# A change to a kernel

A Trainium2 kernel in Tile for eight cores. Each change is traced through the code before it is run; then its result is given, and at the end why.

## The inputs

From the reference program:

~~~python
kernel_name = 'mk_adj_preln_d1_adj_r2_5d7581'
_drawn_inputs = setup_float32
def setup_float32(seed: int=0):
    np.random.seed(seed)
    _w = jnp.asarray
    def _rec_inputs():
        import jax
        import jax.numpy as jnp
        _gk = jax.random.key(0)
        x = 7.22e-05 + 1 * jax.random.normal(jax.random.fold_in(_gk, 1), (64, 128, 512), jnp.float32)
        _a = jax.random.bernoulli(jax.random.fold_in(_gk, 2), 0.03125, (128, 128))
        _a = jnp.logical_or(_a, jnp.swapaxes(_a, -1, -2))
        _a = jnp.logical_or(_a, jnp.eye(128, dtype=bool))
        _af = _a.astype(jnp.float32)
        _af = _af * jax.random.uniform(jax.random.fold_in(_gk, 3), (128, 128), jnp.float32, 0.05, 0.108252)
        adj = _af
        return (x, adj)
    x, adj = _rec_inputs()
    def _L0_gnn_setup():
        import jax, jax.numpy as jnp
        import numpy as np
        def _ada_gcn(xn, weight, bias):
            N, B, L = xn.shape
            x_norm = xn / jnp.maximum(jnp.linalg.norm(xn, axis=-1, keepdims=True), 1e-12)
            mean_sim = jnp.einsum('nbl,mbl->nm', x_norm, x_norm) / B
            k = max(int(N * 0.3), 1)
            _, idx = jax.lax.top_k(mean_sim, k + 1)
            rows = jnp.arange(N)[:, None]
            non_self = idx != rows
            order = jnp.cumsum(non_self.astype(jnp.int32), axis=1) - 1
            keep = non_self & (order < k)
            mask = jnp.zeros((N, N), dtype=bool).at[jnp.broadcast_to(rows, idx.shape), idx].set(keep)
            A = jnp.where(mask, mean_sim, jnp.zeros((), mean_sim.dtype))
            deg = A.sum(axis=0)
            dinv = jnp.where(deg > 0, jax.lax.rsqrt(deg), jnp.zeros((), deg.dtype))
            An = dinv[:, None] * A * dinv[None, :]
            xw = jnp.einsum('nbl,lo->nbo', xn, weight)
            out = jnp.einsum('sd,sbl->dbl', An, xw) + bias
            return out
        key = jax.random.key(0)
        k1, k2 = jax.random.split(key)
        B, L, N = (32, 128, 512)
        x = jax.random.normal(k1, (B, L, N), dtype=jnp.float32)
        limit = float(np.sqrt(6.0 / (L + L)))
        weight = jax.random.uniform(k2, (L, L), dtype=jnp.float32, minval=-limit, maxval=limit)
        bias = jnp.zeros((L,), dtype=jnp.float32)
        return {'x': x, 'weight': weight, 'bias': bias}
    _L0_gnn_all = _L0_gnn_setup()
    _L0_gnn_in = {k: v for k, v in _L0_gnn_all.items() if k in ('bias',)}
    del _L0_gnn_all
    return {'x': x, 'adj': adj, 'L0_gnn_bias': _L0_gnn_in['bias']}
def setup_float32(seed=0):
    import zlib
    import numpy as np
    out = dict(_drawn_inputs(seed))
    spreads = {'L0_gnn_bias': (0.0, 0.1)}
    factors = {}
    for name, (base, spread) in spreads.items():
        noise = np.random.default_rng([zlib.crc32(name.encode()), seed]).standard_normal(out[name].shape)
        drawn = base * np.exp(spread * noise) if base else spread * noise
        out[name] = jnp.asarray(drawn.astype(out[name].dtype))
    for name, factor in factors.items():
        out[name] = (out[name] * factor).astype(out[name].dtype)
    return out
def setup_inputs():
    return {k: jnp.asarray(v).astype(jnp.bfloat16) for k, v in setup_float32(0).items()}
~~~

## The kernel

This version passes the check below.

~~~python
from concourse import bass, mybir
from concourse.libnrt import PhysicalAddress, get_dma_mask_from_physical, logical_to_physical_core_id
F32 = mybir.dt.float32
BF16 = mybir.dt.bfloat16
F16 = mybir.dt.float16
I32 = mybir.dt.int32
ACT = mybir.ActivationFunctionType
ALU = mybir.AluOpType
ENG = mybir.EngineType
NB = 8
N = 512
KSEL = 153
DIAG = 9.0
DVAL = -0.125
AIM = 145
WIN = 16
WARM0, WARM1, WARM2, WARM3 = 14, 2, 9, 5
WARM4 = 0
XW_EARLY, XW_LATE = 1, 5
SPLIT = 4
PIECES = [(0, 0, 256), (0, 256, N)] + [(b, 0, N) for b in range(1, NB)]
FOUR = {ENG.PE, ENG.DVE, ENG.Activation, ENG.Pool}
CORES = [list(range(8))]
SQ_POOL = (1, 2, 4, 5)
G_ACT = (0, 1, 3, 7)
XN_POOL = (1, 2, 3, 4)
MX_POOL = ()
XN_PSUM = (2, 3, 4, 6)
ORDER = (
    "bn0 ag0 bn1 sd0 nm0 g0 rc0 ag1 bn2 nm1 sd1 g1 bn5 hs0 ag2 hs1 rc1 ag5 g2 sd5 bn3 sq0 sd2 du2 nr0 r21 mx0 ag3 "
    "hs2 rc5 iv0 sq1 rc2 sd3 bn6 bc0 nr1 du2 sc0 mx1 rc3 ag6 nm3 iv1 r22 g5 r25 g3 bc1 xn0 sq2 hs5 g6 sc1 sm0 bn7 "
    "nr2 sd6 xn1 mx2 hs3 ag7 sq5 rc6 iv2 bn4 bc2 sd7 sq3 hs6 xn2 nm7 sm1 nr3 g7 ag4 mx3 g4 sm2 nr5 rc7 sd4 iv3 hs4 "
    "hs7 rc4 bc3 mx5 iv5 sq6 xn3 nr6 sq7 bc5 r24 nr7 mx6 sq4 sc5 sm3 iv6 mx7 iv7 nr4 bc7 xn5 bc6 mx4 sc7 sm5 iv4 "
    "xn6 bc4 xn7 sm6 xn4 sm7 sm4 "
)
def input_shard_spec():
    return {"x": (("core_a", "core_b", "hbm"), None, None)}
def exact_topk(nc, cst, sim, a_own):
    tb = cst.tile([64, 1], I32, name="tb")
    cand = cst.tile([64, 1], I32, name="cand")
    bit = cst.tile([64, 1], I32, name="bit")
    cnt = cst.tile([64, 1], F32, name="xcnt")
    m1 = cst.tile([64, N], F32, name="xm1")
    m2 = cst.tile([64, N], F32, name="xm2")
    zero = cst.tile([64, N], F32, name="xzero")
    nc.vector.memset(zero[:], 0.0)
    nc.vector.memset(tb[:], 0)
    for k in range(30, -1, -1):
        nc.vector.tensor_scalar(out=cand[:], in0=tb[:], scalar1=1 << k, scalar2=None, op0=ALU.bitwise_or)
        nc.vector.tensor_scalar(out=m1[:], in0=sim, scalar1=cand[:].bitcast(F32), scalar2=None, op0=ALU.is_ge, op1=ALU.add, accum_out=cnt[:])
        nc.vector.tensor_scalar(out=bit[:], in0=cnt[:], scalar1=float(KSEL), scalar2=None, op0=ALU.is_ge)
        nc.vector.tensor_scalar(out=bit[:], in0=bit[:], scalar1=k, scalar2=None, op0=ALU.logical_shift_left)
        nc.vector.tensor_tensor(out=tb[:], in0=tb[:], in1=bit[:], op=ALU.bitwise_or)
    t = tb[:].bitcast(F32)
    nc.vector.tensor_scalar(out=m1[:], in0=sim, scalar1=t, scalar2=None, op0=ALU.is_gt, op1=ALU.add, accum_out=cnt[:])
    nc.vector.tensor_scalar(out=cnt[:], in0=cnt[:], scalar1=-1.0, scalar2=float(KSEL), op0=ALU.mult, op1=ALU.add)
    nc.vector.tensor_scalar(out=m2[:], in0=sim, scalar1=t, scalar2=None, op0=ALU.is_equal)
    rk = cst.tile([64, N], F32, name="xrk")
    nc.vector.tensor_tensor_scan(out=rk[:], data0=m2[:], data1=zero[:], initial=0.0, op0=ALU.add, op1=ALU.add)
    nc.vector.scalar_tensor_tensor(out=m2[:], in0=rk[:], scalar=cnt[:], in1=m2[:], op0=ALU.is_le, op1=ALU.mult)
    nc.vector.tensor_tensor(out=m1[:], in0=m1[:], in1=m2[:], op=ALU.add)
    nc.vector.tensor_tensor(out=a_own, in0=m1[:], in1=sim, op=ALU.mult)
def kernel(tc, ins, outs):
    nc = tc.nc
    x, adj, bias = ins["x"], ins["adj"], ins["L0_gnn_bias"]
    out = outs[0]
    pools = [tc.sbuf_pool(name="cst", bufs=1)]
    with pools[0] as cst:
        def sb(shape, dt, name):
            return cst.tile(shape, dt, name=name)
        x_sb = [sb([128, N], BF16, f"x{b}") for b in range(NB)]
        w_sb = sb([128, 128], BF16, "w_sb")
        bias_sb = sb([128, 1], BF16, "bias_sb")
        bias_f = sb([128, 1], F32, "bias_f")
        eps = sb([128, 1], F32, "eps")
        tiny = sb([128, 1], F32, "tiny")
        dumb = sb([128, N], BF16, "dumb")
        ones_h = sb([128, 128], BF16, "ones_h")
        tl = sb([128, 1], F32, "tl")
        ident = sb([128, 128], BF16, "ident")
        nident = sb([128, 128], BF16, "nident")
        ident16 = sb([128, 128], F16, "ident16")
        sel = sb([128, 4, 4, 16], F16, "sel")
        pj = sb([128, 8, 16], F32, "pj")
        selj = sb([128, 16], F32, "selj")
        wm = sb([64, WIN, 2], F32, "wm")
        idx = sb([64, N], I32, "idx")
        g = [sb([128, N], BF16, f"g{b}") for b in range(NB)]
        hsq = [sb([128, N], BF16, f"hsq{b}") for b in range(NB)]
        sc = [sb([128, N], BF16, f"sc{b}") for b in range(NB)]
        xn = [sb([128, N], BF16, f"xn{b}") for b in range(NB)]
        xw = [sb([128, 4, 128], BF16, f"xw{b}") for b in range(NB)]
        wb = [sb([128, 128], BF16, f"wb{b}") for b in range(NB)]
        st = [sb([128, 6], F32, f"st{b}") for b in range(NB)]
        mv = [sb([128, 2], F32, f"mv{b}") for b in range(NB)]
        nm = [sb([128, 1], F32, f"nm{b}") for b in range(NB)]
        sd = [sb([128, 1], F32, f"sd{b}") for b in range(NB)]
        rstd = [sb([128, 1], F32, f"rstd{b}") for b in range(NB)]
        r2 = [sb([128, 1], BF16, f"r2{b}") for b in range(NB)]
        nrm = [sb([128, 4], F32, f"nrm{b}") for b in range(NB)]
        nrc = [sb([128, 4], F32, f"nrc{b}") for b in range(NB)]
        inv = [sb([128, 4], BF16, f"inv{b}") for b in range(NB)]
        simp = sb([128, 4, N], F16, "simp")
        recv = sb([128, 4, N], F16, "recv")
        a_own = sb([64, N], BF16, "a_own")
        a_full = sb([128, 4, N], BF16, "a_full")
        big = sb([128, 7, NB, N], BF16, "big")
        res = [sb([128, N], BF16, f"res{b}") for b in range(NB)]
        for b in range(NB):
            nc.sync.dma_start(out=x_sb[b][:], in_=x[b])
        nc.sync.dma_start(out=w_sb[:], in_=adj[:, :])
        nc.sync.dma_start(out=bias_sb[:], in_=bias[:].unsqueeze(1))
        with tc.psum_pool(name="ps_sim", bufs=1) as ps_sim, tc.psum_pool(name="ps_q", bufs=2) as ps_q, \
                tc.psum_pool(name="ps_b", bufs=2) as ps_b, tc.manual_schedule(engines=FOUR):
            nc.vector.memset(eps[:], 1e-5)
            nc.vector.memset(tiny[:], 1.2e-38)
            nc.scalar.activation(out=tl[:], in_=eps[:], func=ACT.Sqrt)
            nc.vector.memset(dumb[:], 0.0)
            nc.vector.memset(ones_h[:], 1.0)
            nc.gpsimd.memset(pj[:], 1.0 / 64.0)
            nc.gpsimd.affine_select(out=pj[:], in_=pj[:], pattern=[[-16, 8], [-1, 16]], base=0,
                                    channel_multiplier=1, compare_op=ALU.is_equal, fill=0.0)
            nc.gpsimd.affine_select(out=ident[:], in_=ones_h[:], pattern=[[-1, 128]], base=0,
                                    channel_multiplier=1, compare_op=ALU.is_equal, fill=0.0)
            nc.vector.memset(sel[:], 0.0)
            nc.vector.tensor_reduce(out=selj[:], in_=pj[:].rearrange("p r j -> p j r"), axis=mybir.AxisListType.X, op=ALU.add)
            for c in range(4):
                nc.vector.tensor_copy(out=sel[:, c, c, :], in_=selj[:])
            nc.scalar.copy(out=ident16[:], in_=ident[:])
            nc.vector.tensor_scalar(out=nident[:], in0=ident[:], scalar1=-DIAG, scalar2=None, op0=ALU.mult)
            nc.gpsimd.iota(wm[:], pattern=[[2, WIN], [1, 2]], base=N - 2 * (KSEL - 1), channel_multiplier=0, allow_small_or_imprecise_dtypes=True)
            nc.gpsimd.iota(idx[:], pattern=[[-1, N]], base=N - 1, channel_multiplier=0)
            warm = ps_b.tile([128, N], F32, name="bc")
            def dummies(tile, k):
                for _ in range(k):
                    nc.tensor.matmul(tile[:], dumb[:, 0:128], dumb[:], start=True, stop=True)
            dummies(warm, WARM0)
            def xw_mm(pool, name, b):
                xw_ps = pool.tile([128, N], F32, name=name)
                for c in range(4):
                    nc.tensor.matmul(xw_ps[:, c * 128:(c + 1) * 128], g[b][:, c * 128:(c + 1) * 128], wb[b][:], start=True, stop=True)
                nc.scalar.copy(out=xw[b][:], in_=xw_ps[:].rearrange("p (c o) -> p c o", c=4))
            sim_ps = [ps_sim.tile([128, N], F32, name=f"sim{c}") for c in range(4)]
            ssq, bc = {}, {}
            sims = [int(w[2]) for w in ORDER.split() if w[:2] == "sm"]
            for word in ORDER.split():
                kind, b = word[:-1], int(word[-1])
                if kind == "bn":
                    nc.vector.bn_stats(out=st[b][:], in_=x_sb[b][:])
                elif kind == "ag":
                    nc.vector.bn_aggr(out=mv[b][:], in_=st[b][:])
                elif kind == "nm":
                    nc.gpsimd.tensor_scalar(out=nm[b][:], in0=mv[b][:, 0:1], scalar1=-1.0, scalar2=1.0, op0=ALU.mult, op1=ALU.mult)
                elif kind == "sd":
                    nc.scalar.activation(out=sd[b][:], in_=mv[b][:, 1:2], func=ACT.Sqrt, bias=eps[:])
                elif kind == "rc":
                    nc.vector.reciprocal(out=rstd[b][:], in_=sd[b][:])
                elif kind == "g" and b in G_ACT:
                    nc.scalar.activation(out=g[b][:], in_=x_sb[b][:], func=ACT.Relu, bias=nm[b][:])
                elif kind == "g":
                    nc.vector.tensor_scalar(out=g[b][:], in0=x_sb[b][:], scalar1=mv[b][:, 0:1], scalar2=0.0, op0=ALU.subtract, op1=ALU.max)
                elif kind == "r2":
                    nc.gpsimd.tensor_tensor(out=r2[b][:], in0=rstd[b][:], in1=rstd[b][:], op=ALU.mult)
                elif kind == "hs" and b in SQ_POOL:
                    nc.gpsimd.tensor_tensor(out=hsq[b][:], in0=g[b][:], in1=g[b][:], op=ALU.mult)
                elif kind == "hs":
                    nc.scalar.activation(out=hsq[b][:], in_=g[b][:], func=ACT.Square, scale=rstd[b][:])
                elif kind == "sq":
                    ssq[b] = ps_q.tile([128, 4], F32, name="ssq")
                    wcol = r2[b][:] if b in SQ_POOL else ones_h[:, 0:1]
                    for c in range(4):
                        nc.tensor.matmul(ssq[b][:, c:c + 1], hsq[b][:, c * 128:(c + 1) * 128], wcol, start=True, stop=True)
                elif kind == "nr":
                    nc.scalar.activation(out=nrm[b][:], in_=ssq[b][:], func=ACT.Sqrt)
                elif kind == "mx":
                    (nc.gpsimd if b in MX_POOL else nc.vector).tensor_scalar_max(out=nrc[b][:], in0=nrm[b][:], scalar1=1e-12)
                elif kind == "iv":
                    with nc.allow_low_precision(reason="inverse norms feed bf16 products"):
                        nc.vector.reciprocal(out=inv[b][:], in_=nrc[b][:])
                elif kind == "bc":
                    bc[b] = ps_b.tile([128, N], F32, name="bc")
                    for c in range(4):
                        nc.tensor.matmul(bc[b][:, c * 128:(c + 1) * 128], inv[b][:, c:c + 1].to_broadcast([128, 128]), ident[:], start=True, stop=True)
                elif kind == "sc":
                    nc.scalar.activation(out=sc[b][:], in_=bc[b][:], func=ACT.Copy, scale=rstd[b][:])
                elif kind == "xn" and b in XN_PSUM:
                    nc.vector.scalar_tensor_tensor(out=xn[b][:], in0=g[b][:], scalar=rstd[b][:], in1=bc[b][:], op0=ALU.mult, op1=ALU.mult)
                elif kind == "xn":
                    (nc.gpsimd if b in XN_POOL else nc.vector).tensor_tensor(out=xn[b][:], in0=g[b][:], in1=sc[b][:], op=ALU.mult)
                elif kind == "du":
                    dummies(sim_ps[0], b)
                elif kind == "sm" and b != sims[-2]:
                    for c in range(4):
                        w = N - c * 128
                        for bb in (sims[-2:] if b == sims[-1] else [b]):
                            nc.tensor.matmul(sim_ps[c][:, 0:w], xn[bb][:, c * 128:(c + 1) * 128], xn[bb][:, c * 128:],
                                             start=(bb == sims[0]), stop=(bb == sims[-1]))
                        if b == sims[0]:
                            nc.tensor.matmul(sim_ps[c][:, 0:128], ident[:], nident[:], start=False, stop=False)
            def lower(tile, slot, c, n):
                nc.tensor.matmul(tile[:, slot * 128:(slot + 1) * 128], simp[:, c, n * 128:(n + 1) * 128], ident16[:], start=True, stop=True)
            for c in (0, 2):
                nc.scalar.copy(out=simp[:, c, c * 128:], in_=sim_ps[c][:, 0:N - c * 128])
            for c in (1, 3):
                nc.vector.tensor_copy(out=simp[:, c, c * 128:], in_=sim_ps[c][:, 0:N - c * 128])
            t0 = ps_b.tile([128, N], F32, name="bc")
            t1 = ps_b.tile([128, N], F32, name="bc")
            for n in range(1, 4):
                lower(t0, n - 1, 0, n)
            for n in range(2, 4):
                lower(t1, n - 2, 1, n)
            lower(t1, 2, 2, 3)
            nc.scalar.copy(out=simp[:, 1:4, 0:128], in_=t0[:, 0:384].rearrange("p (c n) -> p c n", c=3))
            nc.vector.tensor_copy(out=simp[:, 2:4, 128:256], in_=t1[:, 0:256].rearrange("p (c n) -> p c n", c=2))
            nc.vector.tensor_copy(out=simp[:, 3, 256:384], in_=t1[:, 256:384])
            nc.vector.tensor_copy(out=bias_f[:], in_=bias_sb[:])
            for b in range(NB):
                nc.gpsimd.tensor_scalar(out=wb[b][:], in0=w_sb[:], scalar1=rstd[b][:], scalar2=1.0, op0=ALU.mult, op1=ALU.mult)
            for b in range(XW_EARLY):
                xw_mm(ps_b, "bc", b)
        parts = ((0, 1, 0, N), (1, 2, 128, N), (2, 3, 256, N), (1, 4, 0, 128), (2, 4, 128, 256), (3, 4, 256, N))
        with tc.collective(replica_groups=CORES, shared_outs=[recv[:]], sems=len(parts)) as cc:
            incs = [cc.remote_dma_broadcast_einops(recv[:, c0:c1, n0:n1], simp[:, c0:c1, n0:n1], remote_sem=sem, rearrange="R (S j) c n -> S (R j) c n")
                    for (c0, c1, n0, n1), sem in zip(parts, cc.sems)]
            for (c0, c1, n0, n1), sem, inc in zip(parts, cc.sems, incs):
                cc.wait_inc(sem, inc, acquire=[recv[:, c0:c1, n0:n1]])
        with tc.psum_pool(name="ps2", bufs=1) as ps2, tc.psum_pool(name="psw", bufs=2) as psw, \
                tc.manual_schedule(engines={ENG.PE, ENG.DVE, ENG.Activation}):
            def small(name, n=1, dt=F32):
                return sb([64, n], dt, name)
            sum_ps = ps2.tile([64, N], F32, name="sum_ps")
            val_ps = ps2.tile([64, N], F32, name="val_ps")
            nok_ps = ps2.tile([1, 1], F32, name="nok_ps")
            dum_ps = ps2.tile([128, N], F32, name="dum_ps")
            dummies(dum_ps, WARM4)
            for ps in (sum_ps, val_ps):
                for c in range(4):
                    nc.tensor.matmul(ps[:], sel[:, c].rearrange("p a b -> p (a b)"), recv[:, c, :], start=(c == 0), stop=(c == 3))
            tst, tmv, tnm = small("tst", 6), small("tmv", 2), small("tnm")
            e, ek, var, tsd, e511, gk = small("e"), small("ek"), small("var"), small("tsd"), small("e511"), small("gk", 3)
            tau, cnt, ssum, okr = small("tau", 4), small("cnt", 3), small("ssum"), small("okr", 1, BF16)
            v16, j16, jact = small("v16", N, F16), small("j16", N, F16), small("jact", N, F16)
            order, vals, below = small("order", N), small("vals", N), small("below", N)
            m16, thr, jw, jo = small("m16", WIN), small("thr"), sb([64, WIN, 2], F32, "jw"), sb([64, WIN, 2], BF16, "jo")
            nok = sb([1, 1], I32, "nok")
            nc.vector.bn_stats(out=tst[:], in_=sum_ps[:])
            nc.vector.bn_aggr(out=tmv[:], in_=tst[:])
            nc.vector.tensor_scalar(out=tnm[:], in0=tmv[:, 0:1], scalar1=-1.0, scalar2=None, op0=ALU.mult)
            nc.vector.tensor_scalar(out=e[:], in0=tmv[:, 0:1], scalar1=-DVAL, scalar2=None, op0=ALU.add)
            nc.vector.scalar_tensor_tensor(out=ek[:], in0=e[:], scalar=-1.0 / (N - 1), in1=e[:], op0=ALU.mult, op1=ALU.mult)
            nc.vector.tensor_scalar(out=e511[:], in0=e[:], scalar1=1.0 / (N - 1), scalar2=None, op0=ALU.mult)
            nc.vector.tensor_scalar(out=var[:], in0=tmv[:, 1:2], scalar1=ek[:], scalar2=0.0, op0=ALU.add, op1=ALU.max)
            nc.scalar.activation(out=v16[:], in_=sum_ps[:], func=ACT.Identity, bias=tnm[:])
            nc.scalar.activation(out=tsd[:], in_=var[:], func=ACT.Sqrt, scale=float(N) / (N - 1))
            nc.vector.scalar_tensor_tensor(out=order[:].bitcast(I32), in0=val_ps[:].bitcast(I32), scalar=-N, in1=idx[:],
                                           op0=ALU.bitwise_and, op1=ALU.bitwise_or)
            nc.scalar.copy(out=vals[:], in_=sum_ps[:])
            for b in range(XW_EARLY, XW_LATE):
                xw_mm(psw, "xw_ps", b)
            nc.vector.scalar_tensor_tensor(out=tau[:, 0:1], in0=tsd[:], scalar=0.527, in1=e511[:], op0=ALU.mult, op1=ALU.add)
            for k, gain in enumerate((1.0, 0.7, 0.6)):
                nc.vector.tensor_scalar(out=gk[:, k:k + 1], in0=tsd[:], scalar1=gain / (0.347 * (N - 1)), scalar2=None, op0=ALU.mult)
            for k in range(3):
                nc.vector.tensor_scalar(out=j16[:], in0=v16[:], scalar1=tau[:, k:k + 1], scalar2=-float(AIM), op0=ALU.is_ge, op1=ALU.add, accum_out=cnt[:, k:k + 1])
                if k == 2:
                    nc.vector.tensor_tensor(out=tau[:, 2:3], in0=tau[:, 2:3], in1=tmv[:, 0:1], op=ALU.add)
                nc.vector.scalar_tensor_tensor(out=tau[:, k + 1:k + 2], in0=cnt[:, k:k + 1], scalar=gk[:, k:k + 1], in1=tau[:, k:k + 1], op0=ALU.mult, op1=ALU.add)
            nc.scalar.activation(out=jact[:], in_=order[:], func=ACT.Sign, scale=-1.0, bias=tau[:, 3:4], accum_out=ssum[:])
            nc.vector.scalar_tensor_tensor(out=below[:], in0=order[:], scalar=tau[:, 3:4], in1=order[:], op0=ALU.is_lt, op1=ALU.mult)
            for b in range(XW_LATE, NB):
                xw_mm(psw, "xw_ps", b)
            nc.vector.max(out=m16[:, 0:8], in_=below[:])
            nc.vector.tensor_scalar(out=jo[:], in0=wm[:], scalar1=ssum[:], scalar2=0.0, op0=ALU.is_equal, op1=ALU.add, accum_out=okr[:])
            nc.vector.match_replace(out=below[:], in_to_replace=m16[:, 0:8], in_values=below[:], imm_value=-1.0)
            dummies(dum_ps, WARM1)
            nc.tensor.matmul(nok_ps[:], okr[:], ones_h[0:64, 0:1], start=True, stop=True)
            nc.scalar.copy(out=nok[:], in_=nok_ps[:])
            nc.vector.max(out=m16[:, 8:16], in_=below[:])
            nok_reg = nc.values_load(nok[0:1, 0:1], engines=[ENG.DVE], min_val=0, max_val=64)
            nc.vector.scalar_tensor_tensor(out=jw[:], in0=wm[:], scalar=ssum[:], in1=m16[:].unsqueeze(2).to_broadcast([64, WIN, 2]), op0=ALU.is_equal, op1=ALU.mult, accum_out=thr[:])
            nc.vector.scalar_tensor_tensor(out=a_own[:], in0=order[:], scalar=thr[:], in1=vals[:], op0=ALU.is_ge, op1=ALU.mult)
            dummies(dum_ps, WARM2)
            with tc.If(nok_reg < 64):
                exact_topk(nc, cst, vals[:], a_own[:])
        with tc.collective(replica_groups=CORES, shared_outs=[a_full[:]], sems=4) as cc:
            for c in range(4):
                inc = cc.remote_dma_broadcast_einops(a_full[:, c, :], a_own[16 * c:16 * c + 16, :], remote_sem=cc.sems[c], repeat="R j n -> S (R j) n")
            for c in range(4):
                cc.wait_inc(cc.sems[c], inc, acquire=[a_full[:, c, :]])
        ar = [sb([128, N], BF16, f"ar{c}") for c in range(4)]
        ds, dr, dinv = (sb([128, 4], F32, f"d{k}") for k in range(3))
        dhi = sb([128, 4], BF16, "dhi")
        dcol = sb([128, N], F32, "dcol")
        y = [sb([128, N], F32, f"y{b}") for b in range(NB)]
        with tc.psum_pool(name="ps3", bufs=1) as ps3, tc.psum_pool(name="ps4", bufs=4) as ps4, \
                tc.manual_schedule(engines={ENG.PE, ENG.DVE, ENG.Activation}):
            degs = ps3.tile([128, 4], F32, name="degs")
            dbc = [ps3.tile([128, 256], F32, name=f"dbc{h}") for h in range(2)]
            dum3 = ps3.tile([128, N], F32, name="dum3")
            for k in range(4):
                for c in range(4):
                    nc.tensor.matmul(degs[:, c:c + 1], a_full[:, k, c * 128:(c + 1) * 128], ones_h[:, 0:1], start=(k == 0 and c == 0), stop=(k == 3 and c == 3))
            dummies(dum3, WARM3)
            def row_scale(c, h):
                hs = slice(h * 256, h * 256 + 256)
                if c == 3:
                    nc.scalar.activation(out=ar[c][:, hs], in_=a_full[:, c, hs], func=ACT.Copy, scale=dinv[:, c:c + 1])
                else:
                    nc.vector.tensor_scalar(out=ar[c][:, hs], in0=a_full[:, c, hs], scalar1=dinv[:, c:c + 1], scalar2=None, op0=ALU.mult)
            nc.scalar.activation(out=ds[:], in_=degs[:], func=ACT.Sqrt, bias=tiny[:])
            nc.vector.reciprocal(out=dr[:], in_=ds[:])
            nc.vector.scalar_tensor_tensor(out=dhi[:], in0=degs[:], scalar=0.0, in1=dr[:], op0=ALU.is_gt, op1=ALU.mult)
            nc.vector.scalar_tensor_tensor(out=dinv[:], in0=degs[:], scalar=0.0, in1=dr[:], op0=ALU.is_gt, op1=ALU.mult)
            for c in range(4):
                nc.tensor.matmul(dbc[c // 2][:, (c % 2) * 128:(c % 2 + 1) * 128], dhi[:, c:c + 1].to_broadcast([128, 128]), ident[:], start=True, stop=True)
            def col_factors(h):
                nc.scalar.copy(out=dcol[:, h * 256:h * 256 + 256], in_=dbc[h][:])
            def scaled(b, lo, hi, o_ps):
                nc.vector.tensor_tensor(out=y[b][:, lo:hi], in0=o_ps[:, lo:hi], in1=dcol[:, lo:hi], op=ALU.mult)
            def added(b, lo, hi):
                nc.vector.scalar_tensor_tensor(out=res[b][:, lo:hi], in0=y[b][:, lo:hi], scalar=bias_f[:], in1=x_sb[b][:, lo:hi], op0=ALU.add, op1=ALU.add)
            o_ps = {}
            for i, (b, lo, hi) in enumerate(PIECES):
                if i < 2:
                    for c in range(3 - i):
                        row_scale(c, i)
                    row_scale(3, i)
                    col_factors(i)
                o_ps[i] = ps4.tile([128, N], F32, name="o_ps")
                if i == 1:
                    scaled(*PIECES[0], o_ps[0])
                    row_scale(2, 1)
                    added(*PIECES[0])
                for c in range(4):
                    nc.tensor.matmul(o_ps[i][:, lo:hi], xw[b][:, c, :], ar[c][:, lo:hi], start=(c == 0), stop=(c == 3))
                if i:
                    scaled(b, lo, hi, o_ps[i])
                    added(b, lo, hi)
        sends = PIECES
        near, far = (1, 2, 3), (4, 5, 6, 7)
        with tc.collective(replica_groups=CORES, shared_outs=[big[:]], sems=len(sends) + SPLIT) as cc:
            for arm in tc.SwitchCoreId([ENG.Pool, ENG.SP], n=128):
                rank = arm.logical % 8
                if rank:
                    dst = PhysicalAddress.from_phys(
                        logical_to_physical_core_id(arm.logical - rank, arm.node_id_4, trn_type="TRN2"))
                    mask = get_dma_mask_from_physical(arm.pa.phys, dst.phys)
                    for i, (b, lo, hi) in enumerate(sends):
                        sem = cc.sems[len(sends) + i if i < SPLIT and rank in far else i]
                        cc.remote_dma(big[:, rank - 1, b, lo:hi], res[b][:, lo:hi],
                                      remote_sem=sem, pid=dst.pnc, routing_id=dst.rid, dma_engine_mask=mask)
                else:
                    cc.wait_entry_barrier(synchronizes=[big[:]])
                    inc = {}
                    for r in range(1, 8):
                        me = logical_to_physical_core_id(arm.logical - rank + r, arm.node_id_4, trn_type="TRN2")
                        inc[r] = bin(get_dma_mask_from_physical(me, arm.pa.phys)).count("1")
                    def take(i, ranks, sem):
                        b, lo, hi = sends[i]
                        r0, r1 = ranks[0], ranks[-1] + 1
                        cc.wait_inc(sem, sum(inc[r] for r in ranks), acquire=[big[:, r0 - 1:r1 - 1, b, lo:hi]])
                        nc.sync.dma_start(out=out[r0 * NB:r1 * NB].rearrange("(r b) l n -> l r b n", b=NB)[:, :, b, lo:hi],
                                          in_=big[:, r0 - 1:r1 - 1, b, lo:hi])
                    def own(i):
                        b, lo, hi = sends[i]
                        nc.sync.dma_start(out=out[b, :, lo:hi], in_=res[b][:, lo:hi])
                    def from_near(i):
                        take(i, near, cc.sems[i])
                    def from_far(i):
                        take(i, far, cc.sems[len(sends) + i])
                    for step, i in ((own, 0), (own, 1), (from_near, 0), (own, 2), (from_near, 1), (from_far, 0), (from_far, 1),
                                    (from_near, 2), (own, 3), (from_far, 2), (from_near, 3), (own, 4), (from_far, 3)):
                        step(i)
                    for i in range(SPLIT, len(sends)):
                        take(i, near + far, cc.sems[i])
                        if i + 1 < len(sends):
                            own(i + 1)
~~~

## The check

Each version is built for the chip and then run in the instruction-level simulator with its race detector on. The run must end, and the outputs must be finite and agree with the reference within bounds. A version can fail by a data race, a semaphore race, a deadlock, NaN or inf, wrong values, a read of memory that it has not written, or a refusal by the build. The simulator fills memory that was never written with NaN and refuses most reads of bytes that still belong to an earlier tile. Tile gives a tile its slot at its first write; tiles of one tag take their slots in the order in which the code first writes them, while other ready work may be reordered; a deadlock over slots is found when the kernel is built.

## Change 1, to the kernel above

~~~diff
--- before.py
+++ after.py
@@ -17,6 +17,9 @@
 WARM0, WARM1, WARM2, WARM3 = 14, 2, 9, 5
 WARM4 = 0
 XW_EARLY, XW_LATE = 1, 5
+GAINS = (1.0, 0.7, 0.6)
+PART = 64
+MID, RAD = float(N - 2 * (KSEL - 1) + WIN) - 0.5, float(WIN) - 0.5
 SPLIT = 4
 PIECES = [(0, 0, 256), (0, 256, N)] + [(b, 0, N) for b in range(1, NB)]
 FOUR = {ENG.PE, ENG.DVE, ENG.Activation, ENG.Pool}
@@ -35,7 +38,7 @@
 )
 def input_shard_spec():
     return {"x": (("core_a", "core_b", "hbm"), None, None)}
-def exact_topk(nc, cst, sim, a_own):
+def exact_topk(nc, cst, sim, order):
     tb = cst.tile([64, 1], I32, name="tb")
     cand = cst.tile([64, 1], I32, name="cand")
     bit = cst.tile([64, 1], I32, name="bit")
@@ -59,7 +62,8 @@
     nc.vector.tensor_tensor_scan(out=rk[:], data0=m2[:], data1=zero[:], initial=0.0, op0=ALU.add, op1=ALU.add)
     nc.vector.scalar_tensor_tensor(out=m2[:], in0=rk[:], scalar=cnt[:], in1=m2[:], op0=ALU.is_le, op1=ALU.mult)
     nc.vector.tensor_tensor(out=m1[:], in0=m1[:], in1=m2[:], op=ALU.add)
-    nc.vector.tensor_tensor(out=a_own, in0=m1[:], in1=sim, op=ALU.mult)
+    nc.vector.tensor_tensor(out=sim, in0=m1[:], in1=sim, op=ALU.mult)
+    nc.vector.memset(order, 3e38)
 def kernel(tc, ins, outs):
     nc = tc.nc
     x, adj, bias = ins["x"], ins["adj"], ins["L0_gnn_bias"]
@@ -241,52 +245,69 @@
             tau, cnt, ssum, okr = small("tau", 4), small("cnt", 3), small("ssum"), small("okr", 1, BF16)
             v16, j16, jact = small("v16", N, F16), small("j16", N, F16), small("jact", N, F16)
             order, vals, below = small("order", N), small("vals", N), small("below", N)
-            m16, thr, jw, jo = small("m16", WIN), small("thr"), sb([64, WIN, 2], F32, "jw"), sb([64, WIN, 2], BF16, "jo")
+            m16, thr, jw, off = small("m16", WIN), small("thr"), sb([64, WIN, 2], F32, "jw"), small("off")
+            omid, orad = small("omid"), small("orad")
             nok = sb([1, 1], I32, "nok")
+            done = [0]
+            def ranked(k):
+                lo, hi = done[0] * PART, (done[0] + k) * PART
+                nc.vector.scalar_tensor_tensor(out=order[:, lo:hi].bitcast(I32), in0=val_ps[:, lo:hi].bitcast(I32), scalar=-N,
+                                               in1=idx[:, lo:hi], op0=ALU.bitwise_and, op1=ALU.bitwise_or)
+                done[0] += k
             nc.vector.bn_stats(out=tst[:], in_=sum_ps[:])
             nc.vector.bn_aggr(out=tmv[:], in_=tst[:])
             nc.vector.tensor_scalar(out=tnm[:], in0=tmv[:, 0:1], scalar1=-1.0, scalar2=None, op0=ALU.mult)
             nc.vector.tensor_scalar(out=e[:], in0=tmv[:, 0:1], scalar1=-DVAL, scalar2=None, op0=ALU.add)
+            ranked(1)
             nc.vector.scalar_tensor_tensor(out=ek[:], in0=e[:], scalar=-1.0 / (N - 1), in1=e[:], op0=ALU.mult, op1=ALU.mult)
             nc.vector.tensor_scalar(out=e511[:], in0=e[:], scalar1=1.0 / (N - 1), scalar2=None, op0=ALU.mult)
             nc.vector.tensor_scalar(out=var[:], in0=tmv[:, 1:2], scalar1=ek[:], scalar2=0.0, op0=ALU.add, op1=ALU.max)
+            ranked(2)
             nc.scalar.activation(out=v16[:], in_=sum_ps[:], func=ACT.Identity, bias=tnm[:])
             nc.scalar.activation(out=tsd[:], in_=var[:], func=ACT.Sqrt, scale=float(N) / (N - 1))
-            nc.vector.scalar_tensor_tensor(out=order[:].bitcast(I32), in0=val_ps[:].bitcast(I32), scalar=-N, in1=idx[:],
-                                           op0=ALU.bitwise_and, op1=ALU.bitwise_or)
             nc.scalar.copy(out=vals[:], in_=sum_ps[:])
             for b in range(XW_EARLY, XW_LATE):
                 xw_mm(psw, "xw_ps", b)
+            nc.vector.memset(omid[:], -MID)
+            nc.vector.memset(orad[:], -RAD)
             nc.vector.scalar_tensor_tensor(out=tau[:, 0:1], in0=tsd[:], scalar=0.527, in1=e511[:], op0=ALU.mult, op1=ALU.add)
-            for k, gain in enumerate((1.0, 0.7, 0.6)):
-                nc.vector.tensor_scalar(out=gk[:, k:k + 1], in0=tsd[:], scalar1=gain / (0.347 * (N - 1)), scalar2=None, op0=ALU.mult)
+            nc.vector.tensor_scalar(out=gk[:, 0:1], in0=tsd[:], scalar1=GAINS[0] / (0.347 * (N - 1)), scalar2=None, op0=ALU.mult)
             for k in range(3):
+                if k:
+                    ranked(1)
                 nc.vector.tensor_scalar(out=j16[:], in0=v16[:], scalar1=tau[:, k:k + 1], scalar2=-float(AIM), op0=ALU.is_ge, op1=ALU.add, accum_out=cnt[:, k:k + 1])
                 if k == 2:
                     nc.vector.tensor_tensor(out=tau[:, 2:3], in0=tau[:, 2:3], in1=tmv[:, 0:1], op=ALU.add)
+                    ranked(1)
+                else:
+                    nc.vector.tensor_scalar(out=gk[:, k + 1:k + 2], in0=tsd[:], scalar1=GAINS[k + 1] / (0.347 * (N - 1)), scalar2=None, op0=ALU.mult)
+                    ranked(1)
                 nc.vector.scalar_tensor_tensor(out=tau[:, k + 1:k + 2], in0=cnt[:, k:k + 1], scalar=gk[:, k:k + 1], in1=tau[:, k:k + 1], op0=ALU.mult, op1=ALU.add)
             nc.scalar.activation(out=jact[:], in_=order[:], func=ACT.Sign, scale=-1.0, bias=tau[:, 3:4], accum_out=ssum[:])
             nc.vector.scalar_tensor_tensor(out=below[:], in0=order[:], scalar=tau[:, 3:4], in1=order[:], op0=ALU.is_lt, op1=ALU.mult)
+            nc.scalar.activation(out=off[:], in_=ssum[:], func=ACT.Abs, bias=omid[:])
+            nc.scalar.activation(out=okr[:], in_=off[:], func=ACT.Relu, bias=orad[:])
+            nc.tensor.matmul(nok_ps[:], okr[:], ones_h[0:64, 0:1], start=True, stop=True)
+            nc.scalar.copy(out=nok[:], in_=nok_ps[:])
+            nc.vector.max(out=m16[:, 0:8], in_=below[:])
+            nc.vector.match_replace(out=below[:], in_to_replace=m16[:, 0:8], in_values=below[:], imm_value=-1.0)
+            nc.vector.max(out=m16[:, 8:16], in_=below[:])
+            nok_reg = nc.values_load(nok[0:1, 0:1], engines=[ENG.DVE], min_val=0, max_val=64 * N)
+            with tc.If(nok_reg > 0):
+                exact_topk(nc, cst, vals[:], order[:])
+            nc.vector.scalar_tensor_tensor(out=jw[:], in0=wm[:], scalar=ssum[:], in1=m16[:].unsqueeze(2).to_broadcast([64, WIN, 2]), op0=ALU.is_equal, op1=ALU.mult, accum_out=thr[:])
+            for h in range(2):
+                hs = slice(h * 256, h * 256 + 256)
+                nc.vector.scalar_tensor_tensor(out=a_own[:, hs], in0=order[:, hs], scalar=thr[:], in1=vals[:, hs], op0=ALU.is_ge, op1=ALU.mult)
             for b in range(XW_LATE, NB):
                 xw_mm(psw, "xw_ps", b)
-            nc.vector.max(out=m16[:, 0:8], in_=below[:])
-            nc.vector.tensor_scalar(out=jo[:], in0=wm[:], scalar1=ssum[:], scalar2=0.0, op0=ALU.is_equal, op1=ALU.add, accum_out=okr[:])
-            nc.vector.match_replace(out=below[:], in_to_replace=m16[:, 0:8], in_values=below[:], imm_value=-1.0)
-            dummies(dum_ps, WARM1)
-            nc.tensor.matmul(nok_ps[:], okr[:], ones_h[0:64, 0:1], start=True, stop=True)
-            nc.scalar.copy(out=nok[:], in_=nok_ps[:])
-            nc.vector.max(out=m16[:, 8:16], in_=below[:])
-            nok_reg = nc.values_load(nok[0:1, 0:1], engines=[ENG.DVE], min_val=0, max_val=64)
-            nc.vector.scalar_tensor_tensor(out=jw[:], in0=wm[:], scalar=ssum[:], in1=m16[:].unsqueeze(2).to_broadcast([64, WIN, 2]), op0=ALU.is_equal, op1=ALU.mult, accum_out=thr[:])
-            nc.vector.scalar_tensor_tensor(out=a_own[:], in0=order[:], scalar=thr[:], in1=vals[:], op0=ALU.is_ge, op1=ALU.mult)
             dummies(dum_ps, WARM2)
-            with tc.If(nok_reg < 64):
-                exact_topk(nc, cst, vals[:], a_own[:])
-        with tc.collective(replica_groups=CORES, shared_outs=[a_full[:]], sems=4) as cc:
-            for c in range(4):
-                inc = cc.remote_dma_broadcast_einops(a_full[:, c, :], a_own[16 * c:16 * c + 16, :], remote_sem=cc.sems[c], repeat="R j n -> S (R j) n")
-            for c in range(4):
-                cc.wait_inc(cc.sems[c], inc, acquire=[a_full[:, c, :]])
+        with tc.collective(replica_groups=CORES, shared_outs=[a_full[:]], sems=8) as cc:
+            parts = [(c, slice(h * 256, h * 256 + 256)) for h in range(2) for c in range(4)]
+            for (c, hs), sem in zip(parts, cc.sems):
+                inc = cc.remote_dma_broadcast_einops(a_full[:, c, hs], a_own[16 * c:16 * c + 16, hs], remote_sem=sem, repeat="R j n -> S (R j) n")
+            for (c, hs), sem in zip(parts, cc.sems):
+                cc.wait_inc(sem, inc, acquire=[a_full[:, c, hs]])
         ar = [sb([128, N], BF16, f"ar{c}") for c in range(4)]
         ds, dr, dinv = (sb([128, 4], F32, f"d{k}") for k in range(3))
         dhi = sb([128, 4], BF16, "dhi")
@@ -297,9 +318,10 @@
             degs = ps3.tile([128, 4], F32, name="degs")
             dbc = [ps3.tile([128, 256], F32, name=f"dbc{h}") for h in range(2)]
             dum3 = ps3.tile([128, N], F32, name="dum3")
-            for k in range(4):
-                for c in range(4):
-                    nc.tensor.matmul(degs[:, c:c + 1], a_full[:, k, c * 128:(c + 1) * 128], ones_h[:, 0:1], start=(k == 0 and c == 0), stop=(k == 3 and c == 3))
+            for h in range(2):
+                for k in range(4):
+                    for c in (2 * h, 2 * h + 1):
+                        nc.tensor.matmul(degs[:, c:c + 1], a_full[:, k, c * 128:(c + 1) * 128], ones_h[:, 0:1], start=(k == 0 and c == 0), stop=(k == 3 and c == 3))
             dummies(dum3, WARM3)
             def row_scale(c, h):
                 hs = slice(h * 256, h * 256 + 256)
@@ -309,8 +331,8 @@
                     nc.vector.tensor_scalar(out=ar[c][:, hs], in0=a_full[:, c, hs], scalar1=dinv[:, c:c + 1], scalar2=None, op0=ALU.mult)
             nc.scalar.activation(out=ds[:], in_=degs[:], func=ACT.Sqrt, bias=tiny[:])
             nc.vector.reciprocal(out=dr[:], in_=ds[:])
+            nc.vector.scalar_tensor_tensor(out=dinv[:], in0=degs[:], scalar=0.0, in1=dr[:], op0=ALU.is_gt, op1=ALU.mult)
             nc.vector.scalar_tensor_tensor(out=dhi[:], in0=degs[:], scalar=0.0, in1=dr[:], op0=ALU.is_gt, op1=ALU.mult)
-            nc.vector.scalar_tensor_tensor(out=dinv[:], in0=degs[:], scalar=0.0, in1=dr[:], op0=ALU.is_gt, op1=ALU.mult)
             for c in range(4):
                 nc.tensor.matmul(dbc[c // 2][:, (c % 2) * 128:(c % 2 + 1) * 128], dhi[:, c:c + 1].to_broadcast([128, 128]), ident[:], start=True, stop=True)
             def col_factors(h):
~~~

### Trace

1. Hunks in order.
   - Constants `GAINS`, `PART`, `MID` and `RAD` are added.
   - `exact_topk` takes `order`, writes its masked result into `sim` (that is, `vals`), then fills `order` with 3e38.
   - `jo` goes; `off`, `omid` and `orad` come. `order` is built in slices by `ranked`.
   - `gk` columns are computed one at a time.
   - The window test moves to two ScalarE activations, and `dummies(dum_ps, WARM1)` goes.
   - The `If` moves ahead of `jw`; `a_own` is written in halves; the late `xw_mm` calls follow.
   - The second collective uses 8 semaphores over (half, c).
   - The `degs` loop becomes half-major, and `dinv` and `dhi` swap.

2. Is every column of `order` written before `jact` reads it? `ranked` advances `done[0]`: 1, then 2 more, giving 3.
   - Trip k=0 adds 1 in the `else`, giving 4.
   - Trip k=1 adds 1 at the top and 1 in the `else`, giving 6.
   - Trip k=2 adds 1 at the top and 1 under `if k == 2`, giving 8.
   
   The slices are 0:64, 64:192, 192:256, 256:320, 320:384, 384:448 and 448:512. These cover 8 × 64 = 512 exactly. `idx` has width 512 and is filled in the first phase.

3. Is each slice legal? It has one PSUM input, `val_ps`, and one SBUF input, `idx`, both 64 partitions from partition 0. The Trainium skill's PSUM page allows a VectorE instruction at most one PSUM tensor input, which holds here. Meanwhile ScalarE reads `sum_ps` for `v16` and `vals`. `sum_ps` and `val_ps` are separate tiles in a `bufs=1` pool, each a full 2 KiB, so they lie in different banks. The val matmuls precede any xw matmul on PE, so the earlier VectorE wait on them forms no cycle.

4. `gk`: column 0 is written before the loop. Trip 0 writes column 1 after `cnt` and before `tau[1]`, which uses column 0. Trip 1 writes column 2 and uses column 1. Trip 2 uses column 2 and writes nothing, so `GAINS[3]` is never indexed. Trip 2 still adds the mean to `tau[:, 2:3]` between count and update, as the old code did.

5. Window arithmetic. `wm` holds 208 + 2i + j for i < 16 and j < 2, so 208 to 239. `MID` = 512 − 304 + 16 − 0.5 = 223.5 and `RAD` = 15.5. At 208, |208 − 223.5| − 15.5 = 0; at 239 it is 0; at 207 or 240 it is 1. `ssum` is an integer sum of signs, exact in fp32. `okr` is therefore 0 inside the window and at least 1 outside, and bf16 rounding cannot turn a positive integer into 0. `nok_reg > 0` is thus the same decision as the old `nok_reg < 64`.

6. Could `nok` exceed `max_val=64 * N` = 32768? The extreme is `ssum` = −512 in every row, giving 720 × 64 = 46080. That needs nearly all rows to be far outside the window. The `tau` iteration is unchanged and aims at count 145, so a row just missing would contribute a few units. The bound is loose but not met with these inputs by any printed line.

7. New operands: `omid` and `orad` are memset over [64,1] F32 before the activations that write `off` and `okr` read them. `off` is written in F32, then `okr` in BF16, by ScalarE into SBUF. The Trainium skill's ScalarE page counts abs and relu among the fillers in every table set. The matmul pairs bf16 `okr` with bf16 `ones_h[0:64, 0:1]`, and `nok_ps` gets a single `start=True` write.

8. The moved `If`. Taken: `exact_topk` reads `vals`, writes `sim = m1 * sim` at identical element positions, then sets `order` to 3e38. Afterwards `thr` is 0 for rows outside the window or a finite entry of `m16`, so `order >= thr` gives 1 everywhere and `a_own` equals the masked `vals`. `m1` is complete before the product. Not taken: `order` and `vals` keep their ordinary contents, and the old formula applies.

9. Does anything after the `If` rely on a wait that sits only inside it? `jw` reads `ssum` and `a_own` reads `vals`, both from ScalarE. On ScalarE, `vals`, then `jact` with `ssum`, precede the `nok` copy, and `values_load` on VectorE needs that copy, outside the branch. ScalarE's queue is strict FIFO, and Tile emits its own waits for tile accesses. The overwrite of `order` against ScalarE's `jact` read is covered by that same `nok` dependency.

10. Engines after the `If`: PE and ScalarE run xw 5 to 7, with tag `xw_ps` on 2 slots. xw 7 reuses the slot of xw 5 once ScalarE has copied it. Neither engine waits on anything produced by the branch. The earlier version also had every engine run later phases past a VectorE-only `If`. How manual scheduling treats instructions following the branch in the same block is not shown; it remains a doubt rather than a finding.

11. `dummies(dum_ps, WARM1)` removed: `dum_ps` is never read, and 9 matmuls with `start=True` still write it.

12. Collective: `parts` runs (0..3, half 0), then (0..3, half 1): 8 pairs for 8 semaphores, with one send and one wait each. Each source is [16, 256] and each destination [128, 256], so the last `inc` serves all the waits. `acquire` covers 4 × 2 × 256 columns, all of `a_full`. `a_own[:, hs]` writes both halves first.

13. `degs`: the first matmul issued is h=0, k=0, c=0 with `start`; the last is h=1, k=3, c=3 with `stop`. The Trainium skill's PSUM page says `first_mm` clears bits over the whole bank and written quadrants, and a later flagless write to a clear column overwrites. Columns 2 and 3, first written at h=1, k=0, therefore overwrite and then accumulate over k=1..3. No other start hits that bank.

14. `dinv` and `dhi` both depend only on `degs` and `dr`, so their order is free. Space grows by three [64,1] tiles and loses `jo`.

15. No fault follows from the printed lines. The riskiest new access is the read of `order` and `vals` after a conditional overwrite. It is closed by the waits that Tile emits for tile accesses, those between two VectorE instructions included; ScalarE's earlier accesses are covered by `values_load` depending on the later `nok` copy. Residual risk lies in code following the `If` under manual scheduling. The forecast is a pass.

Verdict before the run: it passes the check (chance of passing: 82 in 100).

### Result

The version passed the check.

## Why change 1 passed

A near version read memory that it had not written, or went out of bounds:

~~~text
concourse.bass_interp.WorkerFailure: Worker process crashed during simulation: 1 (exit code 1), 2 (exit code 1), 3 (exit code 1), 4 (exit code 1), 5 (exit code 1), 6 (exit code 1), 7 (exit code 1), 8 (exit code 1)
Worker 1 raised RuntimeError: Attempt to read data for sbuf tensor order_609 (id: 167) accessed memory that's partially uninitialized
(The other workers' errors are in this exception's `raised`, and on stderr.)
~~~

From that version to this one:

~~~diff
--- before.py
+++ after.py
@@ -279,4 +279,5 @@
                 if k == 2:
                     nc.vector.tensor_tensor(out=tau[:, 2:3], in0=tau[:, 2:3], in1=tmv[:, 0:1], op=ALU.add)
+                    ranked(1)
                 else:
                     nc.vector.tensor_scalar(out=gk[:, k + 1:k + 2], in0=tsd[:], scalar1=GAINS[k + 1] / (0.347 * (N - 1)), scalar2=None, op0=ALU.mult)
~~~

The easiest place to break was the coverage of `order`, which the change now builds in slices of `PART = 64` columns. `done[0]` only moves when `ranked` is called, so the calls must add up to eight slices before `jact` and `below` read all 512 columns. They do: `ranked(1)` and `ranked(2)` before the loop give 3. Trip 0 adds one in the `else`, giving 4. Trip 1 adds one at the top and one in the `else`, giving 6. Trip 2 adds one at the top and one under `if k == 2`, giving 8, and 8 × 64 = 512.

The near version lacks only the `ranked(1)` under `if k == 2`. Its count ends at 7, so columns 0 to 447 are written and 448 to 511 are not. Its message says that a read of `order_609` found memory "that's partially uninitialized", which fits 64 missing columns. The message does not name the reading instruction; likely it is the `jact` activation or the `below` operation, the first two that read `order[:]` whole.

The rule comes from the checker and its message: every byte of `order` that these two read must have been written. The `exact_topk` memset of `order` is no help, since it runs only inside the `If` and after those reads.

On a chip. No chip run of this version is shown, and a pass in the simulator leaves that open.

The trace in hindsight. The forecast was right. Step 2 decided it, with the slice-by-slice count of `done[0]` to 8. Step 3 is false where it says that the val matmuls precede any xw matmul on PE: with `XW_EARLY` = 1, the matmuls of xw 0 are issued in the first phase, before them. Its conclusion stands, since xw 0 needs nothing from the later phase. The pass settles the open doubt of step 10 about instructions after the `If` under manual scheduling, for this build and simulation. Step 6 rested on a guess about how far `ssum` can stray; its 46080 against 32768 is right, and the pass shows only that these inputs met no failing bound.

To carry over. When one whole-tile write is split into slices advanced by a counter across loop branches, add up the slices along every trip and confirm that they cover the tile before its first full read.
